# A change to a kernel

A Trainium2 kernel in raw Bass. Each change is traced through the code before it is run; then its result is given, and at the end why.

## The inputs

From the reference program:

~~~python
kernel_name = 'mk_decoder_postln_d1_seqx_r8_6ca796'
~~~

The reference program's inputs, by name, type and shape:

~~~text
x: float32 [32, 128, 128]
ctx_1024: float32 [32, 128, 128]
mask_BxS2_bf0: bool [32, 128]
L0_attn_wq: float32 [128, 128]
L0_attn_wk: float32 [128, 128]
L0_attn_wv: float32 [128, 128]
L0_attn_wo: float32 [128, 128]
L0_xattn_Wq: float32 [128, 128]
L0_xattn_bq: float32 [128]
L0_xattn_Wk: float32 [128, 128]
L0_xattn_bk: float32 [128]
L0_xattn_Wv: float32 [128, 128]
L0_xattn_bv: float32 [128]
L0_ffn_Wr: float32 [8, 128]
L0_ffn_br: float32 [8]
L0_ffn_W1: float32 [8, 512, 128]
L0_ffn_b1: float32 [8, 512]
L0_ffn_W2: float32 [8, 128, 512]
L0_ffn_b2: float32 [8, 128]
L0_ffn_gamma: float32 [128]
L0_ffn_beta: float32 [128]
~~~

## The kernel

This version passes the check below. Parts that the changes do not touch are left out, as marked.

~~~python
from contextlib import ExitStack
import concourse.bass as bass
from concourse import mybir
def decoder_layer(nc, x, ctx_1024, mask, wq, wk, wv, wo, Wq, bq, Wk, bk, Wv, bv,
                  Wr, br, W1, b1, W2, b2, gamma, beta, out):
    F32, BF16, F16 = mybir.dt.float32, mybir.dt.bfloat16, mybir.dt.float16
    U8, U32, I32 = mybir.dt.uint8, mybir.dt.uint32, mybir.dt.int32
    ALU, ACT, AX = mybir.AluOpType, mybir.ActivationFunctionType, mybir.AxisListType
    B, P, D = x.shape
    H, HD = 16, D // 16
    E, F = W1.shape[0], W1.shape[1]
    FC = F // P
    TB = 4
    T = B // TB
    NT = TB * P
    HS = 64
    HR = P // HS
    HG = H // HR
    X_SCALE = 8.0
    HP = 12
    NEG = -1e30
    ROUND = 1.5 * 2.0 ** 23
    A_STEPS, B_STEPS, C_STEPS = 98, 80, 96
    LATE = 3
    CREDIT = 16
    ctx = ExitStack()
    with ctx:
        def sb(name, shape, dt=F32):
            return ctx.enter_context(nc.sbuf_tensor(name, shape, dt))
        counters = []
        def sem(name):
            s = ctx.enter_context(nc.semaphore(name))
            counters.append(s)
            return s
        def after(eng, s, n):
            eng.wait_ge(s, n + CREDIT)
        def after_dma(eng, s, n):
            eng.wait_ge(s, 16 * (n + CREDIT))
        class Chain:
            def __init__(self, eng, s):
                self.eng, self.s, self.n, self.turn = eng, s, 0, 0
            def __call__(self, instruction):
                instruction.then_inc(self.s, 1)
                self.n += 1
            def settle(self):
                self.eng.wait_ge(self.s, self.n + self.turn)
        X = sb("X", [P, B, D])
        Y = sb("Y", [P, B, D])
        w_raw = sb("w_raw", [P, 4, D])
        w_abs = sb("w_abs", [P, 4])
        w_mean = sb("w_mean", [P, 4])
        w_inv = sb("w_inv", [P, 4])
        w_t = sb("w_t", [P, 4, D])
        w_int = sb("w_int", [P, 4, D], BF16)
        w_intT = sb("w_intT", [P, 4, D], BF16)
        W_raw = sb("W_raw", [P, 3, D])
        W_T = sb("W_T", [P, 3, D])
        b_qkv = sb("b_qkv", [P, 3, D])
        gam = sb("gam", [P, D])
        bet = sb("bet", [P, D])
        W1_raw = sb("W1_raw", [P, E * FC, D])
        b1_rows = sb("b1_rows", [E * FC, P])
        W1_hi = sb("W1_hi", [P, E * FC, P], F16)
        W1_lo = sb("W1_lo", [P, E * FC, P], F16)
        W2_raw = sb("W2_raw", [P, E, F])
        W2_hi = sb("W2_hi", [P, E * FC, D], F16)
        W2_lo = sb("W2_lo", [P, E * FC, D], F16)
        w_top_abs = sb("w_top_abs", [P, 2])
        w_scale = sb("w_scale", [P, 2])
        b2_scale = sb("b2_scale", [P, 1])
        o_scale = sb("o_scale", [P, 1])
        Wr_raw = sb("Wr_raw", [E, D])
        br_col = sb("br_col", [E, 1])
        Wr_T = sb("Wr_T", [P, E])
        b2_rep = sb("b2_rep", [3 * E, D])
        b2_rest = sb("b2_rest", [3 * E, 2, D])
        b2_parts = sb("b2_parts", [3 * E, 3, D], BF16)
        ident = sb("ident", [P, P])
        ident16 = sb("ident16", [P, P], BF16)
        ones = sb("ones", [P, P])
        sel = sb("sel", [3 * E, E, P], BF16)
        diag = sb("diag", [3 * E, 3, E])
        half = sb("half", [P, B])
        mask8 = sb("mask8", [B, P], U8)
        mask_f = sb("mask_f", [B, P])
        mask_neg = sb("mask_neg", [P, B])
        spare = sb("spare", [P, 1])
        spare_pool = sb("spare_pool", [P, 1])
        eiota = sb("eiota", [P, TB, E])
        PS = ctx.enter_context(nc.psum_tensor("PS", [P, 8, 512], F32))
        x_sq = ctx.enter_context(nc.semaphore("x_sq"))
        x_ms = ctx.enter_context(nc.semaphore("x_ms"))
        x_rms = ctx.enter_context(nc.semaphore("x_rms"))
        x_scaled = ctx.enter_context(nc.semaphore("x_scaled"))
        w1_in = ctx.enter_context(nc.semaphore("w1_in"))
        w_int_ready = ctx.enter_context(nc.semaphore("w_int_ready"))
        w_ready = ctx.enter_context(nc.semaphore("w_ready"))
        w_scaled = ctx.enter_context(nc.semaphore("w_scaled"))
        w_top_ready = ctx.enter_context(nc.semaphore("w_top_ready"))
        small_psum = ctx.enter_context(nc.semaphore("small_psum"))
        small_ready = ctx.enter_context(nc.semaphore("small_ready"))
        wT_psum = ctx.enter_context(nc.semaphore("wT_psum"))
        w_high = ctx.enter_context(nc.semaphore("w_high"))
        x0_in = ctx.enter_context(nc.semaphore("x0_in"))
        x_in = ctx.enter_context(nc.semaphore("x_in"))
        w_in = ctx.enter_context(nc.semaphore("w_in"))
        xw_in = ctx.enter_context(nc.semaphore("xw_in"))
        ffn_in = ctx.enter_context(nc.semaphore("ffn_in"))
        out_done = ctx.enter_context(nc.semaphore("out_done"))
        consts = ctx.enter_context(nc.semaphore("consts"))
        prep_pe = ctx.enter_context(nc.semaphore("prep_pe"))
        prep_dve = ctx.enter_context(nc.semaphore("prep_dve"))
        prep_act = ctx.enter_context(nc.semaphore("prep_act"))
        prep_pool = ctx.enter_context(nc.semaphore("prep_pool"))
        w_abs_ready = ctx.enter_context(nc.semaphore("w_abs_ready"))
        w_split = ctx.enter_context(nc.semaphore("w_split"))
        b1_psum = ctx.enter_context(nc.semaphore("b1_psum"))
        dve_chain = ctx.enter_context(nc.semaphore("dve_chain"))
        act_chain = ctx.enter_context(nc.semaphore("act_chain"))
        pool_chain = ctx.enter_context(nc.semaphore("pool_chain"))
        ssq1 = sb("ssq1", [P, B])
        amax1 = sb("amax1", [P, B])
        rms1 = sb("rms1", [P, B])
        clip1 = sb("clip1", [P, B])
        rec1 = sb("rec1", [P, B])
        s1 = sb("s1", [P, B])
        inv1 = sb("inv1", [P, B])
        inv1sq = sb("inv1sq", [P, B])
        w_qk = sb("w_qk", [P, 1])
        c_qk = sb("c_qk", [P, B])
        c_v = sb("c_v", [P, B])
        yn = sb("yn", [P, TB, D])
        xq_f = sb("xq_f", [P, TB, D])
        xq = sb("xq", [P, TB, D], BF16)
        xqT = sb("xqT", [P, TB, P], BF16)
        qkv = sb("qkv", [P, 4, 3 * D])
        QK = sb("QK", [P, 4, 2, H, HS], BF16)
        QKT = sb("QKT", [P, 8, HG, P], BF16)
        prod1 = QK[:].rearrange("p a b c d -> p (a b c d)").bitcast(F32).rearrange("p (a b) -> p a b", a=2)
        prod2 = QKT[:].rearrange("p a b c -> p (a b c)").bitcast(F32).rearrange("p (a b) -> p a b", a=2)
        S1 = sb("S1", [P, D])
        S1m = sb("S1m", [P, H])
        S1d = sb("S1d", [P, 2, H * H])
        E1 = sb("E1", [P, 2, H * H])
        E1sum = sb("E1sum", [P, 2, H])
        E1inv = sb("E1inv", [P, 4, H])
        hctx = sb("hctx", [P, 2, D])
        ysq = sb("ysq", [P, TB, D])
        ssq2 = sb("ssq2", [P, TB])
        ms2 = sb("ms2", [P, TB])
        amax2 = sb("amax2", [P, TB])
        rms2 = sb("rms2", [P, TB])
        clip2 = sb("clip2", [P, TB])
        rec2 = sb("rec2", [P, TB])
        s2 = sb("s2", [P, TB])
        f2 = sb("f2", [P, TB])
        yq_f = sb("yq_f", [P, TB, D])
        yq = sb("yq", [P, TB, D], BF16)
        yqT = sb("yqT", [P, TB, P], BF16)
        z1 = sb("z1", [P, TB, D])
        bn1 = sb("bn1", [P, TB, 6])
        mv1 = sb("mv1", [P, TB, 2])
        ve1 = sb("ve1", [P, TB])
        minus_mean1 = sb("minus_mean1", [P, TB])
        z1c = sb("z1c", [P, TB, D])
        rstd1 = sb("rstd1", [P, TB])
        shuffle = nc.dram_tensor("shuffle", [B, H, P, HD], F32, kind="Internal").ap()
        xq_ready = sem("xq_ready")
        xqT_psum = sem("xqT_psum")
        xqT_ready = sem("xqT_ready")
        qkv_psum = sem("qkv_psum")
        qkv_ready = sem("qkv_ready")
        qk_prod = sem("qk_prod")
        s1_ready = sem("s1_ready")
        e1_ready = sem("e1_ready")
        av_prod = sem("av_prod")
        av_share = sem("av_share")
        s_psum = sem("s_psum")
        hctx_psum = sem("hctx_psum")
        hctx_ready = sem("hctx_ready")
        shuffled = sem("shuffled")
        y_in = sem("y_in")
        ysq_ready = sem("ysq_ready")
        ms2_ready = sem("ms2_ready")
        rms2_ready = sem("rms2_ready")
        s2_ready = sem("s2_ready")
        y_normal = sem("y_normal")
        yq_f_ready = sem("yq_f_ready")
        yq_ready = sem("yq_ready")
        yqT_psum = sem("yqT_psum")
        yqT_ready = sem("yqT_ready")
        wo_psum = sem("wo_psum")
        z1_ready = sem("z1_ready")
        ve1_ready = sem("ve1_ready")
        rstd1_ready = sem("rstd1_ready")
        z1_centered = sem("z1_centered")
        x1_ready = sem("x1_ready")
        x1s = sb("x1s", [P, TB, D])
        cs = sb("cs", [P, TB, D])
        x1T = sb("x1T", [P, TB, P])
        cT = sb("cT", [P, TB, P])
        qk_f = sb("qk_f", [P, 2, 2, D])
        qk_rest = sb("qk_rest", [P, 2, D])
        Va = sb("Va", [P, 8, D])
        HO = 8 * (HD + 1)
        VF = 8 * (HO + HD + 1)
        frames = W2_raw[:].rearrange("p a b -> p (a b)")
        v_frame = frames[:, 0:4 * VF].rearrange("p (b a c) -> p b a c", b=2, a=2)
        outT = frames[0:HO, 4 * VF:4 * VF + 2 * P]
        QT, QmT, KT = QKT[:, 0:2], QKT[:, 2:4], QKT[:, 4:8]
        m2 = sb("m2", [P, H])
        m_neg = sb("m_neg", [P, H])
        m_rest = sb("m_rest", [P, 1, H])
        PT = W1_raw[:].rearrange("p (a h) q -> p a h q", a=2)
        sum2 = sb("sum2", [P, H])
        rsum2 = sb("rsum2", [P, H])
        att2 = sb("att2", [P, TB, D])
        z2 = yq_f
        bn2 = sb("bn2", [P, TB, 6])
        mv2 = sb("mv2", [P, TB, 2])
# ... lines 221 to 306 left out
        def bc(ap, n):
            return ap.unsqueeze(2).broadcast_to((ap.shape[0], ap.shape[1], n))
        def batch(t, i):
            return bass.ds(TB * t + i, 1)
        def tile(t):
            return bass.ds(TB * t, TB)
# ... lines 313 to 328 left out
        def slots(j, side, first, end, by=1):
            return QK[:, j, side, :, 0:6 * HD].rearrange("p h (s d) -> p h s d", d=HD)[:, :, first:end:by, :]
        def heads(ap):
            return ap.rearrange("p (h d) -> p h d", h=H)
        def banks(a):
            return PS[:, 2 * a:2 * a + 2, :]
        def half_heads(ap, a):
            pat = "p (g r) q -> p r g q" if len(ap.shape) == 3 else "p (g r) -> p r g"
            return ap[:, 8 * a:8 * a + 8].rearrange(pat, r=HR)
        def qk_products(eng, i, first, end):
            n = end - first
            q = qkv[:, i, 0:D].rearrange("p (d h a) -> p d h a", a=1, d=HD)[:, :, first:end, :]
            k = qkv[:, i, D:2 * D].rearrange("p (d a t) -> p d a t", a=1, t=H)
            return eng.tensor_tensor(prod1[:, i % 2, :].rearrange("p (d h t) -> p d h t", d=HD, h=H)[:, :, first:end, :],
                                     q.broadcast_to((P, HD, n, H)), k.broadcast_to((P, HD, n, H)), ALU.mult)
        def av_products(eng, i, first, end):
            n = end - first
            a = E1[:, i % 2, H * first:H * end].rearrange("p (h t a) -> p t h a", a=1, t=H)
            v = qkv[:, i, 2 * D:].rearrange("p (t a d) -> p t a d", a=1, t=H)
            return eng.tensor_tensor(prod2[:, i % 2, :].rearrange("p (t h d) -> p t h d", t=H, h=H)[:, :, first:end, :],
                                     a.broadcast_to((P, H, n, HD)), v.broadcast_to((P, H, n, HD)), ALU.mult)
        expert_slots = {(0, 3): (0, 1), (1, 0): (2,), (1, 1): (3, 4), (1, 2): (5, 6), (1, 3): (7,)}
        W_BANKS = ((5, 4), (3, 0))
        def experts_at(u, j):
            return zip(expert_slots.get((u, j), ()), W_BANKS) if isinstance(u, int) else ()
        def diagonal(b):
            return v_frame[:, b].rearrange("p a (n c) -> p a n c", n=8)[:, :, :, 0:HD + 1]
        NC = E * FC
        def prepared(g):
            return (1, g + 2) if g + 2 < E else (0, g + 2 - E)
        block = ctx.enter_context(nc.Block())
        def bcast_dma(eng, dst, src, s):
            eng.dma_start(dst, src.rearrange("(a n) -> a n", a=1).broadcast_to((P, src.shape[0]))).then_inc(s, 16)
# ... lines 362 to 405 left out
        def _(pool):
# ... lines 407 to 432 left out
            def stage_x(u):
                after(pool, x1_ready, u + 1)
                after(pool, x1T_psum, u)
                pool.tensor_copy(x1s[:], X[:, tile(u), :]).then_inc(x1s_ready, 1)
# ... lines 437 to 451 left out
            def a_turn(u, parity, there):
                first = isinstance(u, int) and u == 0
                for j in range(TB):
                    k = TB * u + j
                    l, i = divmod(j - 1, TB)
                    if there(-l):
                        after(pool, qkv_ready, k)
                        after(pool, s1_ready, k - 2)
                        qk_products(pool, i, 0, HP).then_inc(qk_prod, 1)
                    if j == 0 and there(2):
                        after(pool, ms2_ready, u - 1)
                        pool.tensor_tensor(rms2[:], ms2[:], half[:, 0:TB], ALU.pow).then_inc(rms2_ready, 1)
                    if j == 0 and isinstance(u, int) and u == T + 1:
                        prepare_cross_attention()
                    if j == 3 and there(2):
                        after(pool, ve1_ready, u - 1)
                        pool.tensor_tensor(rstd1[:], ve1[:], half[:, 0:TB], ALU.pow).then_inc(rstd1_ready, 1)
                    l, i = divmod(j - 2, TB)
                    if there(-l):
                        after(pool, e1_ready, k - 1)
                        after(pool, hctx_ready, k - 3)
                        av_products(pool, i, 0, HP).then_inc(av_prod, 1)
                    if first and j == 2:
                        pool.wait_ge(x_ms, 2)
# ... lines 476 to 480 left out
            def invert_roots(u):
                after(pool, ve2_ready, u - 1)
                pool.tensor_tensor(rstd2[:], ve2[:], half[:, 0:TB], ALU.pow).then_inc(rstd2_ready, 1)
# ... lines 484 to 545 left out
            def expert(g, banks):
                for n in range(4):
                    pe.transpose(PS[:, banks[0], n * P:(n + 1) * P], W1_raw[:, 4 * g + n, :], ident[:])
                    last = pe.transpose(PS[:, banks[1], n * P:(n + 1) * P],
                                        W2_raw[:, g, n * P:(n + 1) * P], ident[:])
                last.then_inc(wT_psum, 1)
# ... lines 552 to 619 left out
                def spread(bank, j, side, ready):
                    for g in range(HG):
                        last = pe.transpose(PS[:, bank, g * 64:(g + 1) * 64].bitcast(BF16),
                                            QK[:, j, side, HR * g:HR * g + HR, :].rearrange("p h r -> p (h r)"),
                                            ident16[:])
                    last.then_inc(ready, 1)
                def half_scores(a, left, right, used, ready):
                    for g in range(HG // 2):
                        for r in range(HR):
                            rows = slice(HS * r, HS * r + used)
                            last = pe.matmul(PS[:, 2 * a + r, g * P:(g + 1) * P], left[rows, HG // 2 * a + g, :],
                                             right[rows, HG // 2 * a + g, :], start=True, stop=True)
                    last.then_inc(ready, 1)
                for j in range(TB):
                    k = TB * u + j - 1
                    l, i = divmod(j - 3, TB)
                    if there(-l):
                        after(pe, qT_ready, k - 1)
                        after(pe, kT_ready, k - 1)
                        for a in range(2):
                            after(pe, p_ready, 2 * (k - 5) + a + 1)
                            after(pe, max_done, 2 * (k - 3) + a + 1)
                            half_scores(a, QT[:, i % 2], KT[:, i], 6 * HD + 1, score_psum)
                    l, i = divmod(j - 1, TB)
                    if there(-l):
                        if i == 0:
                            after(pe, x1T_ready, u + 1)
                            after(pe, cT_ready, u + 1)
                        after(pe, qkv_copied, k)
                        pe.matmul(PS[:, 6, 0:D], x1T[:, i, :], W_T[:, 0, :], start=True, stop=True)
                        pe.matmul(PS[:, 6, D:3 * D], cT[:, i, :], W_T[:, 1:3, :].rearrange("p a d -> p (a d)"),
                                  start=True, stop=True).then_inc(proj_psum, 1)
                    if there(-((j - 7) // TB)):
                        after(pe, outT_ready, k - 5)
                        for a in range(2):
                            last = pe.transpose(PS[:, 7, a * HO:(a + 1) * HO], outT[:, a * P:(a + 1) * P],
                                                ident[0:HO, 0:HO])
                        last.then_inc(out_psum, 1)
                    l, i = divmod(j - 4, TB)
                    if there(-l):
                        after(pe, m_ready, k - 2)
                        after(pe, qT_ready, k - 1 if there(-((j - 3) // TB)) else B)
                        after(pe, qmT_ready, k - 3)
                        spread(4, i, 0, qmT_psum)
                    l, i = divmod(j - 2, TB)
                    if there(-l):
                        after(pe, split_ready, k)
                        after(pe, kT_ready, k - 1)
                        spread(5, i, 1, kT_psum)
                    def half_outputs(a):
                        l, i = divmod(j - 6, TB)
                        if there(-l):
                            after(pe, p_ready, 2 * (k - 5) + a + 1)
                            after(pe, att_ready, k - 5)
                            after(pe, v_ready, k - 4)
                            for n in range(8):
                                last = pe.matmul(PS[0:HO, 7, a * P:(a + 1) * P], v_frame[:, i % 2, a, HO * n:HO * (n + 1)],
                                                 PT[:, i % 2, 8 * a + n, :], start=(n == 0), stop=(n == 7))
                            if a == 1:
                                last.then_inc(pv_psum, 1)
                    def half_shifted(a):
                        l, i = divmod(j - 5, TB)
                        if there(-l):
                            after(pe, qmT_ready, k - 3)
                            after(pe, max_done, 2 * (k - 2) + a + 1 if there(-((j - 3) // TB)) else 2 * B)
                            after(pe, p_ready, 2 * (k - 5) + a + 1)
                            half_scores(a, KT[:, i], QmT[:, i % 2], 6 * HD + 4, scoreT_psum)
                    half_shifted(0)
                    half_outputs(0)
                    l, i = divmod(j - 2, TB)
                    if there(-l):
                        after(pe, qmT_ready, k - 2)
                        spread(4, i, 0, qT_psum)
                    half_shifted(1)
                    half_outputs(1)
                    if j == 0 and there(0):
                        after(pe, x1s_ready, u + 1)
                        after(pe, qT_ready, TB * u - 1)
                        for i in range(TB):
                            last = pe.transpose(PS[:, 4, i * P:(i + 1) * P], x1s[:, i, :], ident[:])
                        last.then_inc(x1T_psum, 1)
                        after_dma(pe, ctx_in, u + 1)
                        after(pe, kT_ready, TB * u - 1)
                        for i in range(TB):
                            last = pe.transpose(PS[:, 5, i * P:(i + 1) * P], cs[:, i, :], ident[:])
                        last.then_inc(cT_psum, 1)
            turns(pe, 2, b_turn)
            after(pe, att_ready, B)
            def c_turn(u, parity, there):
                def down(n, lag):
                    i = NC * (u - lag) + n
                    after(pe, h_lo_ready, i + 1)
                    o = PS[:, 4 + (parity - lag) % 2, :]
                    pe.matmul(o, W2_hi[:, n, :], h_hi[:, n % 4, :], start=False, stop=False)
                    pe.matmul(o, W2_hi[:, n, :], h_lo[:, n % 4, :], start=False, stop=False)
                    pe.matmul(o, W2_lo[:, n, :], h_hi[:, n % 4, :], start=False,
                              stop=(n == NC - 1)).then_inc(down_done, 1)
                for n in range(NC):
                    if n == 0 and there(1):
                        after(pe, oT_ready, u - 2)
                        for a in range(3):
                            pe.matmul(PS[:, 4 + (parity - 1) % 2, :], b2_parts[:, a, :], rwT[:, (parity - 1) % 2, :],
                                      start=(a == 0), stop=False)
                    if there(1):
                        i = NC * (u - 1) + n
                        e = n // FC
                        if n % FC == 0:
                            after(pe, xsplit_ready, E * (u - 1) + e + 1)
                        after(pe, h_lo_ready, i - 3)
                        pe.matmul(PS[:, n % 4, :], W1_hi[:, n, :], x_hi[:, e % 4, :], start=True, stop=False)
                        pe.matmul(PS[:, n % 4, :], W1_hi[:, n, :], x_lo[:, e % 4, :], start=False, stop=False)
                        pe.matmul(PS[:, n % 4, :], W1_lo[:, n, :], x_hi[:, e % 4, :], start=False,
                                  stop=True).then_inc(h_psum, 1)
                    if n < LATE:
                        if there(2):
                            down(NC - LATE + n, 2)
                    elif there(1):
                        down(n - LATE, 1)
                    if n % FC == 1:
                        lag, e = prepared(n // FC)
                        if there(lag):
                            i = E * (u - lag) + e
                            if lag == 0 and e == 0:
                                after(pe, rwT_ready, u + 1)
                            after(pe, xe_ready, i)
                            pe.matmul(PS[:, 6, :], sel[:, e, :], rwT[:, (parity - lag) % 2, :],
                                      start=True, stop=True).then_inc(rwb_psum, 1)
                    if n == 5 and there(2):
                        after(pe, oT_ready, u - 1)
                        after(pe, rwT_ready, u if there(1) else T)
                        for i in range(TB):
                            last = pe.transpose(PS[:, 7, i * D:(i + 1) * D], oT[:, i * P:(i + 1) * P], ident[:])
                        last.then_inc(y3_psum, 1)
                    if n == 9 and there(0):
                        after(pe, xa_ready, u + 1)
                        after(pe, z3_ready, u - 1)
                        after(pe, rwT_ready, u)
                        for i in range(TB):
                            last = pe.transpose(PS[:, 7, i * P:(i + 1) * P], xa[:, i, :], ident[:])
                        last.then_inc(xaT_psum, 1)
                    if n == 12 and there(0):
                        after(pe, xaT_ready, u + 1)
                        for i in range(TB):
                            last = pe.matmul(PS[:, 7, i * E:(i + 1) * E], xaT[:, parity, i * P:(i + 1) * P], Wr_T[:],
                                             start=True, stop=True)
                        last.then_inc(lg_psum, 1)
                    if n == 22 and there(0):
                        after(pe, rw_ready, u + 1)
                        for i in range(TB):
                            last = pe.transpose(PS[0:3 * E, 7, i * 64:(i + 1) * 64].bitcast(BF16),
                                                rw16[:, i, :, :].rearrange("p a e -> p (a e)"), ident16[:])
                        last.then_inc(rwT_psum, 1)
            turns(pe, 2, c_turn)
        @block.scalar
        def _(act):
            def x_squares(first, end):
                for b in range(first, end):
                    last = act.activation(Y[:, b, :], X[:, b, :], ACT.Square, accum_out=ssq1[:, b:b + 1])
                last.then_inc(x_sq, 1)
            act.wait_ge(x0_in, 16)
            x_squares(0, TB)
            act.wait_ge(prep_pe, 3)
            wT = PS[:, 2, 0:256].bitcast(BF16).rearrange("p (a c) -> p a c", a=4)
            act.copy(w_intT[:, 0:2, :].rearrange("p a (d h) -> p a h d", d=HD),
                     wT[:, 0:2, :].rearrange("p a (h d) -> p a h d", h=H))
            act.copy(w_intT[:, 2:4, :], wT[:, 2:4, :]).then_inc(prep_act, 1)
            act.wait_ge(x_scaled, 1)
            def scale_rows(dst, src, scale):
                for i in range(TB):
                    last = act.activation(dst(i), src(i), ACT.Copy, scale=scale(i))
                return last
            def high_weights(g, banks):
                act.wait_ge(wT_psum, g + 1)
                for n, hi in enumerate((W1_hi, W2_hi)):
                    last = act.activation(hi[:, FC * g:FC * g + FC, :].rearrange("p a d -> p (a d)"),
                                          PS[:, banks[n], :], ACT.Copy, scale=w_scale[:, n:n + 1])
                last.then_inc(w_high, 1)
            def a_turn(u, parity, there):
                for j in range(TB):
                    k = TB * u + j
                    l, i = divmod(j - 2, TB)
                    if there(-l):
                        after(act, s1_ready, k - 1)
                        after(act, av_prod, k - 3)
                        act.activation(E1[:, i % 2, :], S1d[:, i % 2, :], ACT.Exp,
                                       scale=c_qk[:, batch(u + l, i)]).then_inc(e1_ready, 1)
                    if isinstance(u, int) and u == 0 and j == 3:
                        act.wait_ge(w_scaled, 1)
                    for g, banks in experts_at(u, j):
                        high_weights(g, banks)
                    if j == 0 and there(0):
                        after(act, xqT_psum, u + 1)
                        after(act, qkv_psum, TB * u)
                        act.copy(xqT[:].rearrange("p a d -> p (a d)"), PS[:, 0, 0:256].bitcast(BF16)).then_inc(xqT_ready, 1)
                    if j == 2 and there(2):
                        after(act, yqT_psum, u - 1)
                        after(act, wo_psum, u - 2)
                        act.copy(yqT[:].rearrange("p a d -> p (a d)"), PS[:, 3, 0:256].bitcast(BF16)).then_inc(yqT_ready, 1)
                    if j == 3 and there(1):
                        after_dma(act, y_in, TB * u)
                        after(act, ms2_ready, u - 1)
                        for i in range(TB):
                            last = act.activation(ysq[:, i, :], Y[:, batch(u - 1, i), :], ACT.Square,
                                                  accum_out=ssq2[:, i:i + 1])
                        last.then_inc(ysq_ready, 1)
                    if j == 3 and there(2):
                        after(act, ve1_ready, u - 1)
                        for i in range(TB):
                            last = act.activation(z1c[:, i, :], z1[:, i, :], ACT.Identity, bias=minus_mean1[:, i:i + 1])
                        last.then_inc(z1_centered, 1)
                        after(act, z1_centered, u - 1)
                    if there(0):
                        after(act, qkv_psum, k + 1)
                        after(act, av_prod, k - 3)
                        after(act, s1_ready, k - 2)
                        act.copy(qkv[:, j, :], PS[:, 1 + j % 2, 0:3 * D]).then_inc(qkv_ready, 1)
                    if j == 0 and there(2):
                        after(act, s2_ready, u - 1)
                        scale_rows(lambda i: yn[:, i, :], lambda i: Y[:, batch(u - 2, i), :],
                                   lambda i: rms2[:, i:i + 1]).then_inc(y_normal, 1)
                        after(act, y_normal, u - 1)
                        scale_rows(lambda i: yq_f[:, i, :], lambda i: yn[:, i, :],
                                   lambda i: s2[:, i:i + 1]).then_inc(yq_f_ready, 1)
                    if j == 3 and there(2):
                        after(act, rstd1_ready, u - 1)
                        scale_rows(lambda i: X[:, batch(u - 2, i), :], lambda i: z1c[:, i, :],
                                   lambda i: rstd1[:, i:i + 1]).then_inc(x1_ready, 1)
                    if isinstance(u, int) and u == 0 and j == 1:
                        act.wait_ge(x_in, 16)
                        x_squares(TB, B)
                    if isinstance(u, int) and u == 0 and j == 2:
                        act.wait_ge(small_psum, 1)
                        act.copy(Wr_T[:], PS[:, 3, 64:64 + E])
                        act.copy(W_T[:].rearrange("p a d -> p (a d)"), PS[:, 3, D:4 * D]).then_inc(small_ready, 1)
            turns(act, 2, a_turn)
            after(act, frames_clear, 1)
            def b_turn(u, parity, there):
                for j in range(TB):
                    k = TB * u + j - 1
                    if there(-((j - 7) // TB)):
                        after(act, pv_psum, k - 5)
                        act.copy(outT, PS[0:HO, 7, 0:2 * P]).then_inc(outT_ready, 1)
                    l, i = divmod(j - 1, TB)
                    if there(-l):
                        after(act, qkv_copied, k + 1)
                        after(act, qmT_psum, k - 3)
                        act.copy(slots(i, 0, 0, 5, 2), heads(qk_f[:, i % 2, 0]).unsqueeze(2).broadcast_to((P, H, 3, HD)))
                        act.copy(slots(i, 1, 3, 6), heads(qk_f[:, i % 2, 1]).unsqueeze(2).broadcast_to((P, H, 3, HD))
                                 ).then_inc(high_ready, 1)
                    l, i = divmod(j - 4, TB)
                    if there(-l):
                        after(act, qmT_psum, k - 2)
                        act.copy(QmT[:, i % 2].rearrange("p a d -> p (a d)"), PS[:, 4, :].bitcast(BF16)
                                 ).then_inc(qmT_ready, 1)
                    def half_exp(a):
                        l, i = divmod(j - 5, TB)
                        if there(-l):
                            after(act, scoreT_psum, 2 * (k - 4) + a + 1)
                            act.activation(half_heads(PT[:, i % 2], a), banks(a).rearrange("p r (g q) -> p r g q", q=P),
                                           ACT.Exp, scale=HD ** -0.5).then_inc(p_ready, 1)
                    half_exp(0)
                    l, i = divmod(j - 2, TB)
                    if there(-l):
                        after(act, qT_psum, k)
                        after(act, score_psum, 2 * (k - 2))
                        act.copy(QT[:, i % 2].rearrange("p a d -> p (a d)"), PS[:, 4, :].bitcast(BF16)
                                 ).then_inc(qT_ready, 1)
                    half_exp(1)
                    l, i = divmod(j - 5, TB)
                    if there(-l):
                        after(act, qkv_copied, k - 3)
                        act.copy(diagonal(i % 2)[:, :, :, 0:HD],
                                 Va[:, (TB * parity + j - 5) % 8].rearrange("p (a n d) -> p a n d", a=2, n=8)
                                 ).then_inc(v_ready, 1)
                    if j == 0 and there(0):
                        after(act, x1T_psum, u + 1)
                        after(act, proj_psum, TB * u)
                        act.copy(x1T[:].rearrange("p a d -> p (a d)"), PS[:, 4, :]).then_inc(x1T_ready, 1)
                        after(act, cT_psum, u + 1)
                        act.copy(cT[:].rearrange("p a d -> p (a d)"), PS[:, 5, :]).then_inc(cT_ready, 1)
            turns(act, 2, b_turn)
            def c_turn(u, parity, there):
                for n in range(NC):
                    if there(1):
                        i = NC * (u - 1) + n
                        after(act, h_psum, i + 1)
                        after(act, down_done, i - 3)
                        act.activation(h_hi[:, n % 4, :], PS[:, n % 4, :], ACT.Relu).then_inc(h_hi_ready, 1)
                    if n == 2 and there(2):
                        after(act, down_done, NC * (u - 1))
                        after(act, y3_psum, u - 2)
                        act.activation(oT, PS[:, 4 + parity, :], ACT.Copy, scale=o_scale[:]).then_inc(oT_ready, 1)
                    if n == 10 and there(0):
                        after(act, xaT_psum, u + 1)
                        after(act, xe_ready, E * (u - 1))
                        act.activation(xaT[:, parity, :], PS[:, 7, :], ACT.Copy, scale=X_SCALE).then_inc(xaT_ready, 1)
                    if n == 17 and there(0):
                        after(act, gap_ready, u + 1)
                        act.activation(eg[:], gap[:], ACT.Exp, scale=1 / X_SCALE).then_inc(eg_ready, 1)
                    if n == 23 and there(0):
                        after(act, rwT_psum, u + 1)
                        act.copy(rwT[:, parity, :], PS[0:3 * E, 7, 0:256].bitcast(BF16)).then_inc(rwT_ready, 1)
            turns(act, 2, c_turn)
        @block.vector
        def _(dve):
            ch = Chain(dve, dve_chain)
            step, settle = ch, ch.settle
            def settle_apart():
                settle()
                dve.memset(spare[:], 0.0)
            dve.wait_ge(w_in, 16 * 5)
            step(dve.tensor_copy(mask_f[:], mask8[:]))
            settle()
            dve.tensor_reduce(w_abs[:], w_raw[:], AX.X, ALU.add, apply_absolute_value=True).then_inc(prep_dve, 1)
            dve.wait_ge(x0_in, 16)
            step(dve.tensor_reduce(amax1[:, 0:TB], X[:, 0:TB, :], AX.X, ALU.max, apply_absolute_value=True))
            dve.wait_ge(x_sq, 1)
            dve.tensor_scalar(ssq1[:, 0:TB], ssq1[:, 0:TB], 1.0 / D, 1e-6, ALU.mult, ALU.add).then_inc(x_ms, 1)
            dve.wait_ge(prep_pe, 2)
            step(dve.tensor_scalar(w_mean[:], PS[:, 0, 0:4], 1.0 / (D * D), 1e-5, ALU.mult, ALU.max))
            step(dve.tensor_scalar(mask_neg[:], PS[:, 1, 0:B], NEG, None, ALU.mult))
            settle()
            step(dve.reciprocal(w_inv[:], w_mean[:]))
            settle()
            step(dve.tensor_tensor(w_t[:], w_raw[:], bc(w_inv[:], D), ALU.mult))
            settle()
            step(dve.tensor_scalar(w_t[:], w_t[:], ROUND, -ROUND, ALU.add, ALU.add))
            settle()
            dve.tensor_scalar(w_int[:], w_t[:], 1.0, -1.0, ALU.min, ALU.max).then_inc(w_int_ready, 1)
            step(dve.tensor_tensor(w_qk[:], w_mean[:, 0:1], w_mean[:, 1:2], ALU.mult))
            def x_scales(first, end):
                b = slice(first, end)
                step(dve.tensor_tensor(clip1[:, b], amax1[:, b], rms1[:, b], ALU.mult))
                settle()
                step(dve.tensor_scalar(clip1[:, b], clip1[:, b], 1e-5, None, ALU.max))
                settle()
                step(dve.reciprocal(rec1[:, b], clip1[:, b]))
                step(dve.tensor_scalar(inv1[:, b], clip1[:, b], 1.0 / 127, None, ALU.mult))
                settle()
                step(dve.tensor_scalar(s1[:, b], rec1[:, b], 127.0, None, ALU.mult))
                step(dve.tensor_tensor(inv1sq[:, b], inv1[:, b], inv1[:, b], ALU.mult))
                step(dve.tensor_scalar(c_v[:, b], inv1[:, b], w_mean[:, 2:3], None, ALU.mult))
                settle()
                dve.tensor_scalar(c_qk[:, b], inv1sq[:, b], w_qk[:], HD ** -0.5, ALU.mult, ALU.mult).then_inc(x_scaled, 1)
            dve.wait_ge(x_rms, 1)
            x_scales(0, TB)
            def center_weights():
                dve.wait_ge(w1_in, 16 * 4)
                step(dve.tensor_tensor(W1_raw[:, :, 0:D - 1], W1_raw[:, :, 0:D - 1],
                                       W1_raw[:, :, D - 1:D].broadcast_to((P, E * FC, D - 1)), ALU.subtract))
                step(dve.tensor_scalar(Wr_raw[:, 0:D - 1], Wr_raw[:, 0:D - 1], Wr_raw[:, D - 1:D], None, ALU.subtract))
                settle()
                step(dve.tensor_copy(Wr_raw[:, D - 1:D], br_col[:]))
                dve.wait_ge(b1_psum, 1)
                dve.tensor_copy(W1_raw[:, :, D - 1], PS[:, 3, 0:E * FC]).then_inc(w_ready, 1)
            def largest_weights():
                dve.wait_ge(w_ready, 1)
                dve.wait_ge(ffn_in, 16 * 4)
                step(dve.tensor_reduce(w_top_abs[:, 0:1], W1_raw[:].rearrange("p a d -> p (a d)"), AX.X, ALU.max,
                                       apply_absolute_value=True))
                step(dve.tensor_reduce(w_top_abs[:, 1:2], W2_raw[:].rearrange("p a d -> p (a d)"), AX.X, ALU.max,
                                       apply_absolute_value=True))
                settle()
                dve.tensor_scalar(w_top_abs[:], w_top_abs[:], 1e-12, None, ALU.max).then_inc(w_abs_ready, 1)
            def weight_scales():
                dve.wait_ge(w_top_ready, 1)
                scale_bits, top_bits = w_scale[:].bitcast(I32), w_top_abs[:].bitcast(I32)
                step(dve.tensor_scalar(top_bits, top_bits, 0xFF << 23, None, ALU.bitwise_and))
                settle()
                for n, target in enumerate((4, 9)):
                    step(dve.tensor_scalar(scale_bits[:, n:n + 1], top_bits[:, n:n + 1], -1.0,
                                           float((254 + target) << 23), ALU.mult, ALU.add))
                settle()
                dve.tensor_scalar(b2_scale[:], w_scale[:, 0:1], w_scale[:, 1:2], X_SCALE, ALU.mult, ALU.mult
                                  ).then_inc(w_scaled, 1)
                dve.wait_ge(w_scaled, 1)
                step(dve.reciprocal(o_scale[:], b2_scale[:]))
                step(dve.tensor_scalar(b2_rep[:], b2_rep[:], b2_scale[0:3 * E, :], None, ALU.mult))
                settle()
                step(dve.tensor_copy(b2_parts[:, 0, :], b2_rep[:]))
                settle()
                step(dve.tensor_tensor(b2_rest[:, 0, :], b2_rep[:], b2_parts[:, 0, :], ALU.subtract))
                settle()
                step(dve.tensor_copy(b2_parts[:, 1, :], b2_rest[:, 0, :]))
                settle()
                step(dve.tensor_tensor(b2_rest[:, 1, :], b2_rest[:, 0, :], b2_parts[:, 1, :], ALU.subtract))
                settle()
                step(dve.tensor_copy(b2_parts[:, 2, :], b2_rest[:, 1, :]))
            def low_weights(g, banks):
                dve.wait_ge(w_high, g + 1)
                for n, (hi, lo) in enumerate(((W1_hi, W1_lo), (W2_hi, W2_lo))):
                    last = dve.scalar_tensor_tensor(lo[:, FC * g:FC * g + FC, :].rearrange("p a d -> p (a d)"),
                                                    PS[:, banks[n], :], w_scale[:, n:n + 1],
                                                    hi[:, FC * g:FC * g + FC, :].rearrange("p a d -> p (a d)"),
                                                    ALU.mult, ALU.subtract)
                    if n == 0:
                        step(last)
                last.then_inc(w_split, 1)
            def norm_stats(z, bn, mv, ve, ready, minus_mean=None):
                for i in range(TB):
                    step(dve.bn_stats(bn[:, i, :], z[:, i, :]))
                settle_apart()
                for i in range(TB):
                    step(dve.bn_aggr(mv[:, i, :], bn[:, i, :]))
                settle()
                if minus_mean is not None:
                    step(dve.tensor_scalar(minus_mean[:], mv[:, :, 0], -1.0, None, ALU.mult))
                dve.tensor_scalar(ve[:], mv[:, :, 1], 1e-5, None, ALU.add).then_inc(ready, 1)
            def norm_apply(o, z, mv, rstd):
                for i in range(TB):
                    last = dve.tensor_scalar(o(i), z[:, i, :], mv[:, i, 0:1], rstd[:, i:i + 1], ALU.subtract, ALU.mult)
                    if i < TB - 1:
                        step(last)
                return last
            def a_turn(u, parity, there):
                first = isinstance(u, int) and u == 0
                for j in range(TB):
                    k = TB * u + j
                    l2, i2 = divmod(j - 2, TB)
                    if there(-l2):
                        after(dve, e1_ready, k - 3)
                        after(dve, qk_prod, k - 1)
                        own = S1[:].rearrange("p (h t) -> p h t", t=H)
                        summed = PS[:, 7, 0:D].rearrange("p (h t) -> p h t", t=H)
                        less = S1d[:, i2 % 2, :].rearrange("p (h t) -> p h t", h=H)
# ... lines 1045 to 1062 left out
                    if there(-l1):
                        after(dve, qkv_ready, k)
                        step(qk_products(dve, i1, HP, H))
                    if there(-l2):
                        after(dve, e1_ready, k - 1)
                        av_products(dve, i2, HP, H).then_inc(av_share, 1)
                        step(dve.tensor_reduce(E1sum[:, i2 % 2, :], E1[:, i2 % 2, :].rearrange("p (h t) -> p h t", h=H),
                                               AX.X, ALU.add))
# ... lines 1071 to 1099 left out
                    if j == 0 and there(2):
                        after(dve, rms2_ready, u - 1)
                        step(dve.tensor_tensor(clip2[:], amax2[:], rms2[:], ALU.mult))
                        settle()
# ... lines 1104 to 1107 left out
                        settle()
                        dve.tensor_scalar(s2[:], rec2[:], 127.0, None, ALU.mult).then_inc(s2_ready, 1)
                    if j == 1 and there(2):
                        after(dve, yq_f_ready, u - 1)
# ... lines 1112 to 1125 left out
            def second_stats(u):
                after(dve, att_ready, TB * (u - 1))
                after(dve, x1_ready, u - 1)
                step(dve.tensor_tensor(z2[:], att2[:], X[:, tile(u - 2), :], ALU.add))
                settle()
                norm_stats(z2, bn2, mv2, ve2, ve2_ready)
            def second_norm(u):
                after(dve, rstd2_ready, u - 1)
                norm_apply(lambda i: X[:, batch(u - 2, i), :], z2, mv2, rstd2).then_inc(x2_ready, 1)
# ... lines 1135 to 1137 left out
                    def half_max(a):
                        if there(-((j - 3) // TB)):
                            after(dve, score_psum, 2 * (k - 2) + a + 1)
                            dve.tensor_reduce(half_heads(m2[:], a), banks(a).rearrange("p r (g t) -> p r g t", t=P),
                                              AX.X, ALU.max).then_inc(max_done, 1)
# ... lines 1143 to 1276 left out
_INS = ["x", "ctx_1024", "mask_BxS2_bf0", "L0_attn_wq", "L0_attn_wk", "L0_attn_wv", "L0_attn_wo",
        "L0_xattn_Wq", "L0_xattn_bq", "L0_xattn_Wk", "L0_xattn_bk", "L0_xattn_Wv", "L0_xattn_bv",
        "L0_ffn_Wr", "L0_ffn_br", "L0_ffn_W1", "L0_ffn_b1", "L0_ffn_W2", "L0_ffn_b2", "L0_ffn_gamma", "L0_ffn_beta"]
def kernel(**inputs):
# ... lines 1281 to 1286 left out
    for name in _INS:
        a = _np.ascontiguousarray(inputs[name])
        arrays[f"in_{name}_dram"] = a
        args.append(nc.dram_tensor(f"in_{name}_dram", a.shape, _mybir.dt.from_np(a.dtype), kind="ExternalInput").ap())
    args.append(nc.dram_tensor("out_dram", inputs["x"].shape, _mybir.dt.float32, kind="ExternalOutput").ap())
# ... lines 1292 to 1295 left out
~~~

## The check

Each version is built for the chip and then run in the instruction-level simulator with its race detector on. The run must end, and the outputs must be finite and agree with the reference within bounds. A version can fail by a data race, a semaphore race, a deadlock, NaN or inf, wrong values, a read of memory that it has not written, or a refusal by the build. The simulator fills memory that was never written with NaN and refuses most reads of bytes that still belong to an earlier tile. The race detector takes semaphore waits and drains, with what follows from them, as order. Queue order serves between TensorE's matmuls and transposes, except in the row-tile case below; on another engine it does not order a compute instruction's write after an earlier compute instruction's read, whatever the distance. It also counts as data races, when nothing orders them, two engines on one PSUM bank and 32-partition quadrant, reads included; two matmuls from different row tiles of one tiling mode into one bank and quadrant; and two Pool instructions in which different Q7 cores both read or both write the same 16 partitions, the cores being counted from each operand's start partition. A wait on an engine's compute instruction covers its earlier compute instructions. Most reads of SBUF or PSUM bytes last written under another tensor's name are refused, padding included.

## Change 1, to the kernel above

~~~diff
--- before.py
+++ after.py
@@ -17,7 +17,7 @@
     HR = P // HS
     HG = H // HR
     X_SCALE = 8.0
-    HP = 12
+    HP = 11
     NEG = -1e30
     ROUND = 1.5 * 2.0 ** 23
     A_STEPS, B_STEPS, C_STEPS = 98, 80, 96
@@ -828,20 +828,22 @@
                             last = act.activation(z1c[:, i, :], z1[:, i, :], ACT.Identity, bias=minus_mean1[:, i:i + 1])
                         last.then_inc(z1_centered, 1)
                         after(act, z1_centered, u - 1)
+                        after(act, rstd1_ready, u - 1)
                     if there(0):
                         after(act, qkv_psum, k + 1)
                         after(act, av_prod, k - 3)
                         after(act, s1_ready, k - 2)
+                        if j == 0 and there(2):
+                            after(act, rms2_ready, u - 1)
                         act.copy(qkv[:, j, :], PS[:, 1 + j % 2, 0:3 * D]).then_inc(qkv_ready, 1)
                     if j == 0 and there(2):
-                        after(act, s2_ready, u - 1)
                         scale_rows(lambda i: yn[:, i, :], lambda i: Y[:, batch(u - 2, i), :],
                                    lambda i: rms2[:, i:i + 1]).then_inc(y_normal, 1)
                         after(act, y_normal, u - 1)
+                        after(act, s2_ready, u - 1)
                         scale_rows(lambda i: yq_f[:, i, :], lambda i: yn[:, i, :],
                                    lambda i: s2[:, i:i + 1]).then_inc(yq_f_ready, 1)
                     if j == 3 and there(2):
-                        after(act, rstd1_ready, u - 1)
                         scale_rows(lambda i: X[:, batch(u - 2, i), :], lambda i: z1c[:, i, :],
                                    lambda i: rstd1[:, i:i + 1]).then_inc(x1_ready, 1)
                     if isinstance(u, int) and u == 0 and j == 1:
~~~

### Trace

1. The hunks, in order.
 - `HP = 12` becomes 11: the split of `qk_products` and `av_products` between Pool (0..HP) and Vector (HP..H); touches `prod1`, `prod2`, `E1`, `qkv`.
 - ScalarE `a_turn`, j == 3, there(2): `after(act, rstd1_ready, u - 1)` now stands before the `qkv` copy.
 - ScalarE, j == 0, there(0) and there(2): a wait on `rms2_ready` at u - 1 precedes the `qkv` copy.
 - ScalarE, j == 0, there(2): the `s2_ready` wait moves from before the `yn` scaling to after `y_normal`.
 - The old `rstd1_ready` wait before the `X` scaling goes.

2. HP. `qk_products(pool, i, 0, HP)` writes d 0..10 of prod1 and `qk_products(dve, i1, HP, H)` writes d 11..15. HD = D // 16, and `E1` slices use H = 16. With P = 128 and `PS[:, 3, D:4 * D]` inside 512 columns, D is 128 if `PS[:, 7, i * D:(i + 1) * D]` for four i fills the bank, so HD = 8. Then prod1's d axis is 8 long and `[:, :, 0:11]` deserves a check: the slice is `[:, :, first:end, :]` on "p d h t", so axis 2 is h, length 16. Step 2's first reading of d is wrong; the split is over heads h. 11 + 5 = 16 heads, no gap.

3. Does `av_products` split consistently? `E1[:, i % 2, H * first:H * end]` gives 0..175 for Pool and 176..255 for Vector, with n = 11 and 5; the output is "p t h d" at `[:, :, first:end, :]`. Both sides match in shape (128, 16, n, 8). Byte starts are multiples of 4 in F32. Does anything else use HP? No printed line outside these four calls does; lines are left out in the Vector and PE parts, where the sums read `prod1` through `qk_prod` or Vector's own step, so the border moved to 11 likely stays within the same semaphores. Queue hazards: Vector's newly taken head 11 is written after `after(dve, qkv_ready, k)`, the same wait as for heads 12..15, and the readers of its earlier contents are the same PE sums that read all heads. Nothing distinguishes head 11.

4. The `rstd1_ready` move at j == 3. Pool issues rstd1 at j == 3 after `after(pool, ve1_ready, u - 1)`, before its `av_products` at j == 3 but after `qk_products` at j == 3. That needs `qkv_ready` k = 4u + 3, meaning the copies through j = 2, and `s1_ready` k - 2. Could ScalarE's j == 3 copy (the (k + 1)th) be needed? `qkv_ready` k is met before it. `s1_ready` at k - 2 = 4u + 1 needs E1 of earlier batches and products up to batch 4u. `ve1_ready` u - 1 comes from Vector's norm_stats, in a left-out part; its z1 rests on `wo_psum`, which rests on `yqT_ready`, incremented at ScalarE j == 2. ScalarE already waits `ve1_ready` u - 1 before the z1c work ahead of the copy, so Vector's part is no new demand. Pool's j == 3 chain asks only for j <= 2 copies. No cycle.

5. Is the guard right? In a turn where there(2) holds but there(0) does not, the wait still stands inside `if j == 3 and there(2)`, and the X scaling follows later under the same condition. rstd1 remains covered.

6. The `rms2_ready` wait at j == 0. Pool issues rms2 at j == 0, after `qk_products` for batch 4u - 1, which waits `qkv_ready` 4u and `s1_ready` 4u - 2. Both concern things before ScalarE's j == 0 copy (the 4u + 1th). `ms2_ready` u - 1 must come from Vector after `ysq_ready` u - 1. The ysq of ScalarE turn v is for tile v - 1, the vth... at turn u - 1, j == 3, it incs to u - 1, so it precedes. Could Vector compute ms2 only after waiting for the j == 0 copy in turn u? Vector's `qk_products` at j == 0 waits `qkv_ready` k = 4u, not 4u + 1. ms2's own line is left out; but ScalarE at j == 3 of turn u waits `ms2_ready` u - 1 and Pool at j == 0 waits it too. Pool's j == 1 `qk_products` stands behind it, so ms2 must not require Pool's j == 1 work. If the line sits at Vector's j == 3 of the previous turn or j == 0, it needs at most batch 4u - 1 products, met by the 4u copies. At Vector j == 1 it would stand behind `qkv_ready` 4u + 1, but the printed Vector `clip2` step at j == 0 waits `rms2_ready` u - 1, so ms2 precedes it on that queue. That closes the cycle question.

7. When there(2) holds without there(0), in the drain turns, the rms2 wait is skipped. Who then orders the `yn` scaling, which reads `rms2[:, i:i + 1]`? The old `s2_ready` wait implied it: Vector waits `rms2_ready` before s2. Now s2_ready is after `y_normal`. Turns u = T = 8 with B = 32, or any T, and T + 1 have there(2) true, there(0) false. ScalarE's earlier waits at such j == 0: `e1` inputs when l = -1 holds, `after(act, s1_ready, k - 1)` and `av_prod` k - 3. At u = T, batch i = 2, `s1_ready` k - 1 = 4T - 1; Vector's and Pool's j == 0 rms2 is later or unrelated. At u = T + 1, there(1) is false, so no `e1` waits stand before it at all.

8. So at T + 1, `yn` reads rms2 for tile T - 1 while Pool writes it, after `ms2_ready` T. Nothing on ScalarE waits for `rms2_ready`. The last ordered event, `ms2_ready` at T - 1 (turn T, j == 3), and `rstd1_ready` cover only the previous rms2. `there` for symbolic turns is unseen, but the end turns must process the last tiles with there(0) false. The Pool write and ScalarE read have no order: a data race, with stale rms2 also possible.

9. Weighing: HP and the rstd1 move close. The forecast is a race on rms2 in the drain turns, where the new wait sits under `if there(0)`. Wrong values could follow, but the detector meets the unordered pair first.

Verdict before the run: it fails with a data race (chance of passing: 6 in 100).

### Result

The version failed with a data race.

~~~text
RaceCondition: Single-core race (core 0)
READ(rms2) without proper synchronization with prior op WRITE(rms2) which is Pool instruction #101, but this READ is only synchronized with Pool instructions through #98.
Prior Instruction I-591 :  PL TensorTensor wait:S[ms2_ready]>=23 out=[dt.float32@rms2_set:[[4, 128], [1, 4]]] in=[dt.float32@ms2_set:[[4, 128], [1, 4]], dt.float32@half_set:[[32, 128], [1, 4]]] op=AluOpType.pow  update:S[rms2_ready]++1
Current Instruction I-5866 : ACT Activation out=[dt.float32@yn_set:[[512, 128], [1, 128]]] in=[dt.float32@Y_set+3072:[[4096, 128], [1, 128]], 0, dt.float32@rms2_set:[[4, 128], [1, 1]], 0] func=ActivationFunctionType.Copy 
~~~

## Trying a fix

Steps 7 and 8 found it, though they settle on turn T + 1. Pool's `ms2_ready` count 23 less `CREDIT` 16 is u - 1 = 7, and ScalarE's `Y` offset 3072 is batch 24: u = 8 = T. The `yn` block needs its own `rms2_ready` wait.

~~~diff
--- before.py
+++ after.py
@@ -838,4 +838,5 @@
                         act.copy(qkv[:, j, :], PS[:, 1 + j % 2, 0:3 * D]).then_inc(qkv_ready, 1)
                     if j == 0 and there(2):
+                        after(act, rms2_ready, u - 1)
                         scale_rows(lambda i: yn[:, i, :], lambda i: Y[:, batch(u - 2, i), :],
                                    lambda i: rms2[:, i:i + 1]).then_inc(y_normal, 1)
~~~

The wait shares the condition of the `yn` scaling, so turns T and T + 1 get it too; elsewhere it repeats a wait already passed. The original waited on `s2_ready` at this place, and that follows `rms2_ready`, so no new cycle arises. `yq_f` keeps its `s2_ready` wait. What remains is a hidden second fault, perhaps in an order that only the earlier `s2_ready` wait gave `yn`; the left-out Vector lines make that unlikely but not excluded. Chance of passing: 90 in 100.

The patched version passed the check.

The run confirms that `yn` is ordered after Pool's `rms2` in the drain turns; the patched version was not run on a chip. The patch cures the fault and gives up nothing of the change: `HP = 11` and both early waits stay, and `s2_ready` is still awaited only before `yq_f`. Where there(0) and there(2) both hold, the added wait repeats the one before the copy and adds no order.

## Why change 1 failed

The message reports the missing order, and the rule is in the Trainium skill's page "Trainium Architecture — The Big Picture": engines run in parallel and synchronise only through semaphores. Before the change the `s2_ready` wait ahead of `yn` gave the order, because Vector waits on `rms2_ready` before it computes `s2`. A chip could be harmed too, since ScalarE could scale with the previous tile's `rms2`; no chip run is shown.

The trace in hindsight. The forecast was right, by the real cause. Steps 7 and 8 decided it: the wait is skipped where there(2) holds without there(0).

Two statements are false. Step 2 says Pool "writes d 0..10 of prod1"; axis 2 of "p d h t" is h, so Pool writes heads 0..10 and Vector 11..15, which the same step corrects. Step 3 speaks of "the same PE sums that read all heads"; the printed `summed` in PSUM is D = 128 columns, eight heads of 16, and `own` in `S1` is as large, so the PE sum holds only half of the 16 heads of `less`. Step 8 places the fault "at T + 1"; that turn is exposed too, but the reported one is T, which step 7 had listed without following to a finding.

Steps 3, 4 and 6 rested partly on left-out Vector and PE lines, and step 8 on the unseen `there`. The pass of the patched version, which keeps `HP = 11` and both early waits, settles the doubts of steps 3, 4 and 6 for the simulator; the message, which reports the race at turn T, bears out the reading of `there`.

To carry over. When a wait that implied another is moved later and a direct wait replaces it, check that the replacement's guard, or some other order, covers every turn in which the read runs, the drain turns of a software pipeline included.
